# A change to a kernel

A Trainium2 kernel in raw Bass. Each change is traced through the code before it is run; then its result is given, and at the end why.

## The inputs

The reference program's inputs, by name, type and shape:

~~~text
x: float32 [2048, 128]
adj: float32 [2048, 2048]
L0_gnn_weight: float32 [257, 128]
L0_gnn_bias: float32 [128]
L0_ffn_hl_w: float32 [4, 32, 128]
L0_ffn_hl_b: float32 [4, 32]
L0_ffn_wq: float32 [4, 4, 32, 32]
L0_ffn_wk: float32 [4, 32, 32]
L0_ffn_wv: float32 [4, 32, 32]
L0_ffn_gate_w: float32 [4, 4, 128]
L0_ffn_gate_b: float32 [4, 4]
L0_ffn_ln_g: float32 [32]
L0_ffn_ln_b: float32 [32]
L0_ffn_fc1_w: float32 [32, 32]
L0_ffn_fc1_b: float32 [32]
L0_ffn_fc2_w: float32 [32, 32]
L0_ffn_fc2_b: float32 [32]
L0_ffn_fnorm_g: float32 [32]
L0_ffn_fnorm_b: float32 [32]
L0_ffn_fgate_w: float32 [4, 128]
~~~

## The kernel

This version passes the check below. Parts that the changes do not touch are left out, as marked.

~~~python
from contextlib import ExitStack
import concourse.bass as bass
from concourse import mybir
F32 = mybir.dt.float32
F32R = mybir.dt.float32r
BF16 = mybir.dt.bfloat16
ALU = mybir.AluOpType
ACT = mybir.ActivationFunctionType
AX = mybir.AxisListType.X
P = 128
S = 2048
H = 128
NH = 4
NE = 4
D = 32
NT = S // P
NG = 4
GT = NT // NG
GW = S // NG
GNN_EPS = 1e-5
# ... lines 21 to 26 left out
STEP_END = [max(i for i, (g, _) in enumerate(SLOTS) if g == gg) for gg in range(NG)]
STEP_START = [min(i for i, (g, _) in enumerate(SLOTS) if g == gg) for gg in range(NG)]
CHUNKS = [(g, c, e, j) for g in range(NG) for c in range(g + 1) for e in range(NE) for j in range(GT)]
NC = len(CHUNKS)
CHUNK_END = [max(i for i, ch in enumerate(CHUNKS) if ch[0] == gg) for gg in range(NG)]
CHUNK_START = [min(i for i, ch in enumerate(CHUNKS) if ch[0] == gg) for gg in range(NG)]
# ... lines 33 to 35 left out
PAIR_LAG = 3
# ... lines 37 to 44 left out
def turns_since(n, ring):
    return min(d for d in range(1, 2 * ring) if bank_of(n - d, ring) == bank_of(n, ring))
SW = 2
def plan_head():
    LEAD_SLOTS = 3
    pieces = []
    for i in range(NS + PAIR_LAG + 1):
        if i < NS:
            scores = [(("scores", i, e), i, SW * (slot_width(i) + (240 if slot_shift(*SLOTS[i]) or SLOTS[i][1] == GT * SLOTS[i][0] else 0)))
                      for e in range(NE)]
        else:
            scores = []
        pieces += scores[:3]
        if 1 <= i <= NS:
            pieces.append((("values", i - 1), i, 4 * slot_width(i - 1) + 190))
        pieces += scores[3:]
        done = i - PAIR_LAG - 1
        if done >= 0 and done % 2 == 0:
            pieces.append((("sums", done // 2), i, 4 * slot_width(done) + 190))
    cost = [chunk_width(g, c, j) + CHUNK_FIXED for g, c, _, j in CHUNKS]
    pace = sum(cost) / sum(width for _, _, width in pieces)
    for lead in range(CHUNK_END[0] + 1, NC):
        steps, n, behind = [], lead, 0.0
        slot_at = {}
        for piece, i, width in pieces:
            steps.append(piece)
            behind += width * pace
            while n < NC + lead and (behind > cost[n % NC] / 2 or piece is pieces[-1][0]):
                steps.append(("chunk", n))
                slot_at[n] = i
                behind -= cost[n % NC]
                n += 1
        if all(slot_at.get(CHUNK_END[g], 0) <= STEP_START[g] - LEAD_SLOTS for g in range(1, NG)):
            return lead, steps, slot_at
    raise ValueError("no lead is enough")
CHUNK_FIXED = 120
LEAD, HEAD_STEPS, CHUNK_SLOT = plan_head()
def build(nc, a, out):
    k_scratch = nc.dram_tensor("k_scratch", (2, NH, D, S), F32, kind="Internal").ap()
    q_scratch = nc.dram_tensor("q_scratch", (2, NH, NE, D, S), F32, kind="Internal").ap()
    sx_scratch = nc.dram_tensor("sx_scratch", (NH, D, S), F32, kind="Internal").ap()
    sum_scratch = nc.dram_tensor("sum_scratch", (NH, NE, S), F32, kind="Internal").ap()
    with ExitStack() as ctx:
        def sb(name, shape, dt=F32):
            return ctx.enter_context(nc.sbuf_tensor(name, shape, dt))
        t = {
            "ident": sb("ident", [P, P]),
            "mask_add": sb("mask_add", [P, GW]),
            "ident_bf": sb("ident_bf", [P, P], BF16),
            "mask_kq": sb("mask_kq", [P, P], BF16),
            "x1": sb("x1", [P, NT, H]),
            "xn": sb("xn", [P, NT, H]),
        }
        graph(nc, a, t)
        t["sxT"] = sb("sxT", [P, S])
        t["gate_w"] = sb("gate_w", [NH * NE, P])
        t["gate_b"] = sb("gate_b", [P, NH * NE])
        t["fc_w"] = sb("fc_w", [D, 2, P])
        t["fc_b"] = sb("fc_b", [P, 2])
        t["fgate_w"] = sb("fgate_w", [NH, P])
        for name in ("ln_g", "ln_b", "fnorm_g", "fnorm_b"):
            t[name] = sb(name, [P, D])
        t["v_all"] = sb("v_all", [P, NH, NT, D])
        t["heads_out"] = sb("heads_out", [P, NH, S])
        project(nc, a, t, k_scratch, q_scratch, sx_scratch)
# ... lines 110 to 127 stand in the diff
        def sem(name):
            return ctx.enter_context(nc.semaphore(name))
        adj = sb("adj", [P, NT, S])
        x = sb("x_in", [P, NT, H])
        xn = t["xn"]
        xnT = sb("xnT", [P, S])
        y = sb("y", [P, NT, H])
        copies = sb("copies", [P, COPY_RING, GW])
        junk = sb("junk", [P, 2, GW])
        accT = sb("accT", [P, GW])
        w12 = sb("w12", [P, 2, H])
        w3 = sb("w3", [P, H])
        bias = sb("bias", [P, 1])
        stats = sb("stats", [P, NT, 6])
        mean_var = sb("mean_var", [P, NT, 2])
        var_eps = sb("var_eps", [P, NT])
        std = sb("std", [P, NT])
        rstd = sb("rstd", [P, NT])
        edge_parts = sb("edge_parts", [P, NT, NG])
        edge = sb("edge", [P, NT])
        strips = [ctx.enter_context(nc.psum_tensor(f"strip{i}", [P, GW], F32)) for i in range(STRIP_RING)]
# ... lines 149 to 155 stand in the diff
        xnT_full, xnT_ready = sem("xnT_full"), sem("xnT_ready")
        y_full, y_ready = sem("y_full"), sem("y_ready")
        strip_full, strip_copied = sem("strip_full"), sem("strip_copied")
        strip_used, product_done = sem("strip_used"), sem("product_done")
        acc_step, acc_copied = sem("acc_step"), sem("acc_copied")
# ... lines 161 to 175 stand in the diff
            pool.memset(t["mask_add"][:], 0.0).then_inc(const_steps, 1)
            pool.memset(t["ident_bf"][:], 0.0).then_inc(const_steps, 1)
            pool.memset(t["mask_kq"][:], 0.0).then_inc(const_steps, 1)
            pool.wait_ge(const_steps, 4)
            for m in (t["ident"], t["ident_bf"]):
                pool.affine_select(out=m[:], in_=m[:], compare_op=ALU.not_equal, fill=1.0, base=0,
                                   pattern=[[-1, P]], channel_multiplier=1).then_inc(consts, 1)
            pool.affine_select(out=t["mask_add"][:, GW - P:GW], in_=t["mask_add"][:, GW - P:GW], compare_op=ALU.is_ge,
                               fill=NEG, base=0, pattern=[[-1, P]], channel_multiplier=1).then_inc(consts, 1)
            pool.affine_select(out=t["mask_kq"][:], in_=t["mask_kq"][:], compare_op=ALU.is_ge, fill=NEG, base=0,
                               pattern=[[1, P]], channel_multiplier=-1).then_inc(consts, 1)
        @block.vector
        def _(dve):
            chain = [0]
            def link(ins):
# ... lines 191 to 246 stand in the diff
            act.activation(std[:], var_eps[:], ACT.Sqrt).then_inc(std_ready, 1)
            for g in range(NG):
# ... lines 249 to 273 stand in the diff
            for g in range(NG):
                pe.wait_ge(xn_ready, g + 1)
                if g >= 2:
                    pe.wait_ge(xnT_ready, g - 1)
                for j in range(GT):
                    last = pe.transpose(acc[g % 2][:, P * j:P * j + P], xn[:, GT * g + j, :], t["ident"][:])
                last.then_inc(xnT_full, 1)
            pe.wait_ge(w_in, 48)
            for g in range(NG):
                pe.wait_ge(xnT_ready, g + 1)
                if g >= 2:
                    pe.wait_ge(y_ready, g - 1)
                for j in range(GT):
                    i = GT * g + j
                    last = pe.matmul(misc[g % 2][:, j, :], xnT[:, P * i:P * i + P], w12[:, 1, :],
                                     start=True, stop=True)
# ... lines 290 to 333 stand in the diff
            return ctx.enter_context(nc.sbuf_tensor(name, shape, dt))
        def sem(name):
            return ctx.enter_context(nc.semaphore(name))
        hl_w = sb("hl_w_in", [P, H])
        hl_wT = sb("hl_wT", [P, P])
        hl_b = sb("hl_b", [P, 1])
        kv_w = sb("kv_w", [D, 2, P])
        kv_wT = sb("kv_wT", [P, 2, P])
        q_w = sb("q_w", [P, NH, D])
        q_wT = sb("q_wT", [P, P])
        xnT = sb("xnT2", [P, S])
        sxT = t["sxT"]
        hi = sb("hi", [P, 3, GW], F32R)
        lo = sb("lo", [P, 3, GW], F32R)
        pt = [ctx.enter_context(nc.psum_tensor(f"pt{i}", [P, GW], F32)) for i in range(2)]
        pw = ctx.enter_context(nc.psum_tensor("pw", [P, 4, P], F32))
        pq = [ctx.enter_context(nc.psum_tensor(f"pq{i}", [P, GW], F32)) for i in range(3)]
        w_in = sem("project_w_in")
        wT_full, wT_ready, zeroed = sem("wT_full"), sem("wT_ready"), sem("zeroed")
        x_full, x_ready = sem("x_full"), sem("x_ready")
        sx_full, sx_ready = sem("sx_full"), sem("sx_ready")
        part_full, hi_ready, lo_ready, part_out = sem("part_full"), sem("hi_ready"), sem("lo_ready"), sem("part_out")
        hi_out = [sem(f"hi_out{i}") for i in range(3)]
        sx_out, late_w_in = sem("sx_out"), sem("late_w_in")
        v_full, v_ready = sem("v_full"), sem("v_ready")
        block = ctx.enter_context(nc.Block())
        PARTS = [("k", 0, g) for g in range(NG)] + [("q", n, g) for n in range(NH) for g in range(NG)]
        xnT_v = t["xn"]
        @block.sync
        def _(sp):
            sp.dma_start(hl_w[:], a["ffn_hl_w"].rearrange("n d h -> (n d) h")).then_inc(w_in, 16)
            sp.dma_start(hl_b[:], a["ffn_hl_b"].rearrange("n (d o) -> (n d) o", o=1)).then_inc(w_in, 16)
            sp.dma_start(kv_w[:, 0, :].rearrange("o (n d) -> o n d", n=NH),
                         a["ffn_wk"].rearrange("n o d -> o n d")).then_inc(w_in, 16)
            sp.dma_start(kv_w[:, 1, :].rearrange("o (n d) -> o n d", n=NH),
                         a["ffn_wv"].rearrange("n o d -> o n d")).then_inc(w_in, 16)
            sp.dma_start(q_w[:], a["ffn_wq"].rearrange("n e o d -> (e o) n d")).then_inc(w_in, 16)
            sp.dma_start(t["gate_w"][:], a["ffn_gate_w"].rearrange("n e f -> (n e) f")).then_inc(late_w_in, 16)
            sp.dma_start(t["fgate_w"][:], a["ffn_fgate_w"]).then_inc(late_w_in, 16)
            for name in ("ln_g", "ln_b", "fnorm_g", "fnorm_b"):
                sp.dma_start(t[name][:], a["ffn_" + name].partition_broadcast(P)).then_inc(late_w_in, 16)
            sp.dma_start(t["gate_b"][:], a["ffn_gate_b"].rearrange("n e -> (n e)").partition_broadcast(P))\
                .then_inc(late_w_in, 16)
            for n in range(NH):
                rows = slice(D * n, D * n + D)
                for k, layer in enumerate(("fc1", "fc2")):
                    sp.dma_start(t["fc_w"][:, k, rows], a[f"ffn_{layer}_w"]).then_inc(late_w_in, 16)
                    sp.dma_start(t["fc_b"][rows, k:k + 1],
                                 a[f"ffn_{layer}_b"].rearrange("(d o) -> d o", o=1)).then_inc(late_w_in, 16)
            sp.wait_ge(sx_ready, NG)
            sp.dma_start(sx_scratch.rearrange("n d s -> (n d) s"), sxT[:]).then_inc(sx_out, 16)
            for i, (what, n, g) in enumerate(PARTS):
                cols = slice(GW * g, GW * g + GW)
                for part, ready, src in ((0, hi_ready, hi), (1, lo_ready, lo)):
                    if what == "k":
                        dst = k_scratch[part].rearrange("n o s -> (n o) s")[:, cols]
                    else:
                        dst = q_scratch[part, n].rearrange("e o s -> (e o) s")[:, cols]
                    sp.wait_ge(ready, i + 1)
                    sp.dma_start(dst, src[:, i % 3, :].bitcast(F32)).then_inc(hi_out[i % 3], 16)
            sp.wait_ge(sx_out, 16)
            sp.wait_ge(late_w_in, 16 * (7 + 4 * NH))
            for i in range(3):
                sp.wait_ge(hi_out[i], 32 * len(range(i, len(PARTS), 3)))
        @block.tensor
        def _(pe):
            pe.wait_ge(w_in, 80)
            pe.transpose(pw[:, 0, :], hl_w[:], t["ident"][:])
            pe.transpose(pw[:, 1, 0:D], kv_w[:, 0, :], t["ident"][0:D, 0:D])
            pe.transpose(pw[:, 2, 0:D], kv_w[:, 1, :], t["ident"][0:D, 0:D])
            pe.transpose(pw[:, 3, :], q_w[:].rearrange("p n d -> p (n d)"), t["ident"][:]).then_inc(wT_full, 1)
            for g in range(NG):
                if g >= 2:
                    pe.wait_ge(x_ready, g - 1)
                for j in range(GT):
                    last = pe.transpose(pt[g % 2][:, P * j:P * j + P], xnT_v[:, GT * g + j, :], t["ident"][:])
                last.then_inc(x_full, 1)
            pe.wait_ge(wT_ready, 1)
            for g in range(NG):
# ... lines 413 to 415 left out
                pe.matmul(pt[g % 2][:], hl_wT[:], xnT[:, GW * g:GW * g + GW], start=True, stop=True).then_inc(sx_full, 1)
            for i, (what, n, g) in enumerate(PARTS):
# ... lines 418 to 420 left out
                cols = slice(GW * g, GW * g + GW)
                if what == "k":
                    last = pe.matmul(pq[i % 3][:], kv_wT[:, 0, :], sxT[:, cols], start=True, stop=True)
                else:
                    rows = slice(D * n, D * n + D)
                    last = pe.matmul(pq[i % 3][:], q_wT[rows, :], sxT[rows, cols], start=True, stop=True)
# ... lines 427 to 438 left out
        def _(act):
            for g in range(NG):
                act.wait_ge(x_full, g + 1)
                act.activation(xnT[:, GW * g:GW * g + GW], pt[g % 2][:], ACT.Copy).then_inc(x_ready, 1)
            for g in range(NG):
                act.wait_ge(sx_full, g + 1)
                act.activation(sxT[:, GW * g:GW * g + GW], pt[g % 2][:], ACT.Identity, bias=hl_b[:]).then_inc(sx_ready, 1)
            for i in range(len(PARTS)):
# ... lines 447 to 449 left out
                act.activation(hi[:, i % 3, :], pq[i % 3][:], ACT.Copy).then_inc(hi_ready, 1)
        @block.vector
        def _(dve):
# ... lines 453 to 456 left out
            for k in range(2):
                for n in range(NH):
                    rows = slice(D * n, D * n + D)
                    dve.tensor_copy(kv_wT[rows, k, rows], pw[rows, 1 + k, 0:D])
# ... lines 461 to 471 left out
def attend(nc, t, k_scratch, q_scratch, sx_scratch, sum_scratch):
    with ExitStack() as ctx:
        def sb(name, shape, dt=F32):
            return ctx.enter_context(nc.sbuf_tensor(name, shape, dt))
        def sem(name):
            return ctx.enter_context(nc.semaphore(name))
# ... lines 478 to 480 left out
        values = sb("values", [P, NT, D])
# ... lines 482 to 495 left out
        ones_ready, key_ones_ready = sem("ones_ready"), sem("key_ones_ready")
        keys_in = [sem(f"keys_in{c}") for c in range(NG)]
        values_in = [sem(f"values_in{c}") for c in range(NG)]
        queries_in = [sem(f"queries_in{g}") for g in range(NG)]
        keys_max_in = [sem(f"keys_max_in{c}") for c in range(NG)]
        features_in = sem("features_in")
        max_row_in = [sem(f"max_row_in{g}") for g in range(NG)]
        scores_full, scores_used = sem("scores_full"), sem("scores_used")
        probs_used = sem("probs_used")
        chunk_full, chunk_used, diagonal_seen = sem("chunk_full"), sem("chunk_used"), sem("diagonal_seen")
        row_max_ready, neg_ready, neg_maxT_ready = sem("row_max_ready"), sem("neg_ready"), sem("neg_maxT_ready")
        pair_ready, pair_summed = sem("pair_ready"), sem("pair_summed")
        out_used, sums_used = sem("out_used"), sem("sums_used")
        sums_out = [sem(f"sums_out{i}") for i in range(2)]
# ... lines 510 to 512 left out
        def load_keys(sp, h, c):
            for r, part in enumerate((0, 1, 0)):
                sp.dma_start(keys[D * r:D * r + D, GW * c:GW * c + GW].bitcast(F32),
                             k_scratch[part, h, :, GW * c:GW * c + GW]).then_inc(keys_in[c], 16)
        def load_keys_max(sp, h, c):
            for r, part in enumerate((0, 1, 0)):
                sp.dma_start(keys_max[D * r:D * r + D, GW * c:GW * c + GW].bitcast(F32),
                             k_scratch[part, h, :, GW * c:GW * c + GW]).then_inc(keys_max_in[c], 16)
        def load_queries(sp, h, g):
            for r, part in enumerate((0, 0, 1)):
# ... lines 523 to 537 left out
        def sp_head(sp, h, last):
            events = []
            for g in range(NG):
# ... lines 541 to 544 left out
                if not last:
                    events.append((step_end + 0.5, next_queries))
# ... lines 547 to 552 left out
                if not (last and g == NG - 1):
                    events.append((step_end + 0.9, feat))
# ... lines 555 to 558 left out
                events.append((step_end + PAIR_LAG + 1.0, sums_to_dram))
                if not last:
# ... lines 561 to 567 left out
                    events.append((slot + 0.4, next_keys))
                    events.append((slot + 1.6, next_values))
                for dh in (0, 1):
                    at = dh * NC + CHUNK_END[g]
                    if at >= LEAD and at < LEAD + NC and not (last and dh):
                        def row(dh=dh, g=g):
                            place_max_row(sp, (h + dh) * NG + g, g)
                        events.append((CHUNK_SLOT[at] + 0.7, row))
                if not last:
                    reader = max(n for n, ch in enumerate(CHUNKS) if ch[1] == g)
# ... lines 578 to 580 left out
                    events.append((CHUNK_SLOT[reader] + 0.3, next_keys_max))
            for _, do in sorted(events, key=lambda x: x[0]):
                do()
        @block.sync
        def _(sp):
# ... lines 586 to 666 left out
        def _(pe):
# ... lines 668 to 674 left out
        def act_sums(act, h, g):
            act.wait_ge(pair_summed, h * NPAIR + PAIR_CREDIT + STEP_END[g] // 2 + 1)
            act.wait_ge(sums_out[g % 2], h * (8 * NG) + g // 2 * 16 + 16)
            act.activation(sums_row[:, g % 2, :], sums[:], ACT.Copy).then_inc(sums_used, 1)
        def act_head(act, h):
            for i in range(NS + 1):
                if i < NS:
# ... lines 682 to 685 left out
                    for e in range(NE):
                        act.wait_ge(scores_full, (h * NS + i) * NE + e + 1)
                        act.activation(probs[:, i % NP_RING, e, 0:n], scores[bank_of(NE * i + e, SCORE_RING)][:, 0:n],
                                       ACT.Exp, scale=SCALE).then_inc(scores_used, 1)
# ... lines 690 to 693 left out
        def _(act):
# ... lines 695 to 699 left out
        def dve_chunk(dve, h, i):
# ... lines 701 to 707 left out
            if c < g:
                dve.reduce_max(chunk_max[:, GT * e + j, c:c + 1], chunk[bank_of(i, CHUNK_RING)][:, 0:n], AX).then_inc(chunk_used, 1)
            else:
                dve.wait_ge(chunk_used, h * NC + i - 1 + CHUNK_RING)
                dve.sem_inc(diagonal_seen, 1)
                dve.tensor_tensor_reduce(
                    out=masked_chunk[:, i % 2, 0:n], in0=chunk[bank_of(i, CHUNK_RING)][:, 0:n], in1=t["mask_add"][:, GW - n:GW], scale=1.0,
                    scalar=-BIG, op0=ALU.add, op1=ALU.max, accum_out=chunk_max[:, GT * e + j, c:c + 1]).then_inc(chunk_used, 1)
            if i % NC == CHUNK_END[g]:
# ... lines 717 to 719 left out
                dve.reduce_max(row_max[:], chunk_max[:, :, 0:g + 1], AX).then_inc(row_max_ready, 1)
# ... lines 721 to 723 left out
                dve.tensor_scalar(neg_max[:, 0:NE * GT], row_max[:], -1.0, None, ALU.mult).then_inc(neg_ready, 1)
# ... lines 725 to 729 left out
        def dve_step_end(dve, h, g):
            dve.wait_ge(probs_used, h * NS + NP_RING + STEP_END[g] + 1)
            dve.wait_ge(features_in, h * (64 * NG) + 64 * (g + 1))
            cols = slice(GW * g, GW * g + GW)
            place = (t["heads_out"][:, h, cols] if isinstance(h, int) else
                     t["heads_out"][:, bass.ds(h, 1), cols].rearrange("p a s -> p (a s)"))
            dve.scalar_tensor_tensor(out=place, in0=features[:], scalar=0.0, in1=outT[:],
                                     op0=ALU.not_equal, op1=ALU.mult).then_inc(out_used, 1)
        def dve_head(dve, h, last):
            for what, n, *_ in HEAD_STEPS:
                if what == "chunk" and not (last and n >= NC):
                    dve_chunk(dve, h, n)
                elif what == "values" and n in STEP_END:
                    dve_step_end(dve, h, STEP_END.index(n))
        @block.vector
        def _(dve):
# ... lines 746 to 755 left out
        def pool_head(pool, h):
            for pair in range(NPAIR):
# ... lines 758 to 763 left out
                pool.tensor_tensor(pair_probs[:, pair % 2, :, 0:n], probs[:, i % NP_RING, :, apart:apart + n],
                                   probs[:, (i + 1) % NP_RING, :, 0:n], ALU.add).then_inc(pair_ready, 1)
        @block.gpsimd
        def _(pool):
# ... lines 768 to 773 left out
def finish(nc, a, t, sum_scratch, out):
    JN = GT * NH
    with ExitStack() as ctx:
        def sb(name, shape, dt=F32):
            return ctx.enter_context(nc.sbuf_tensor(name, shape, dt))
        def sem(name):
            return ctx.enter_context(nc.semaphore(name))
# ... lines 781 to 815 left out
        s = {n: sem(n) for n in names}
# ... lines 817 to 824 left out
        def _(pe):
            ident = t["ident"][:]
            pe.transpose(banks[0][:, 0:NH * NE], t["gate_w"][:], t["ident"][0:NH * NE, 0:NH * NE])
            pe.transpose(banks[0][:, 128:128 + D], t["fc_w"][:, 0, :], t["ident"][0:D, 0:D])
            pe.transpose(banks[0][:, 256:256 + D], t["fc_w"][:, 1, :], t["ident"][0:D, 0:D])
            pe.transpose(banks[0][:, 384:384 + NH], t["fgate_w"][:], t["ident"][0:NH, 0:NH]).then_inc(s["wT_full2"], 1)
            pe.wait_ge(s["wT_ready2"], 1)
            pe.wait_ge(s["sums_in_sem"], 16)
            for i in range(NT):
                last = pe.transpose(banks[7][:, NH * NE * i:NH * NE * i + NH * NE], sums_in[:, P * i:P * i + P],
                                    t["ident"][0:NH * NE, 0:NH * NE])
# ... lines 836 to 841 left out
            for g in range(NG):
# ... lines 843 to 845 left out
                for j in range(GT):
                    last = pe.transpose(banks[4 + g][:, P * j:P * j + P], logitsT[:, g, P * j:P * j + P], ident)
                last.then_inc(s["tok_full"], 1)
            for u in range(NT):
                pe.wait_ge(s["heads_used"], u - 3) if u >= 4 else pe.wait_ge(s["logits_ready"], u + 1)
                for n in range(NH):
                    last = pe.transpose(banks[u % 4][:, P * n:P * n + P], t["heads_out"][:, n, P * u:P * u + P], ident)
                last.then_inc(s["heads_full"], 1)
            for g in range(NG):
                pe.wait_ge(s["shift_ready"], g + 1)
                for j in range(GT):
                    i = GT * g + j
                    last = pe.transpose(banks[4 + g][:, P * j:P * j + P], t["sxT"][:, P * i:P * i + P], ident)
                last.then_inc(s["feat_full"], 1)
            for g in range(NG):
                pe.wait_ge(s["fx_ready"], g + 1)
                for j in range(GT):
                    last = pe.transpose(banks[g][:, P * j:P * j + P],
                                        fx[:, g, NH * j:NH * j + NH, :].rearrange("p n d -> p (n d)"), ident)
# ... lines 865 to 871 left out
            for g in range(NG):
                pe.wait_ge(s["fc_out_ready"], g + 1)
                for j in range(GT):
                    last = pe.transpose(banks[4 + g][:, P * j:P * j + P], fc_out[:, g, P * j:P * j + P], ident)
                last.then_inc(s["back_full"], 1)
            for g in range(NG):
                pe.wait_ge(s["fout_ready"], g + 1)
                for j in range(GT):
                    last = pe.transpose(banks[g][:, P * j:P * j + P],
                                        fx[:, g, NH * j:NH * j + NH, :].rearrange("p n d -> p (n d)"), ident)
# ... lines 882 to 889 left out
        def _(act):
            def stage(waits, done, do):
                for g in range(NG):
                    for w in waits:
                        act.wait_ge(s[w], g + 1)
                    do(g).then_inc(s[done], 1)
            stage(["logits_full"], "logits_ready",
                  lambda g: act.activation(logitsT[:, g, :], banks[g][:], ACT.Copy))
# ... lines 898 to 901 left out
            stage(["vare1_ready"], "std1_ready",
                  lambda g: act.activation(small["std1"][:, g], small["vare1"][:, g], ACT.Sqrt))
            stage(["fxT_full"], "fxT_ready", lambda g: act.activation(fxT[:, g, :], banks[g][:], ACT.Copy))
            stage(["fc1_full"], "hidden_ready",
                  lambda g: act.activation(hidden[:, g, :], banks[4 + g][:], ACT.Relu, bias=t["fc_b"][:, 0:1]))
            stage(["centred2_ready", "var1_ready"], "square2_ready",
                  lambda g: act.activation(square[:, g], centred[:, g], ACT.Square))
            stage(["vare2_ready"], "std2_ready",
                  lambda g: act.activation(small["std2"][:, g], small["vare2"][:, g], ACT.Sqrt))
            stage(["foutT_full", "masked_ready2"], "foutT_ready",
                  lambda g: act.activation(hidden[:, g, :], banks[g][:], ACT.Copy))
# ... lines 913 to 915 left out
        def _(dve):
            def stage(waits, done, do):
                for g in range(NG):
                    for w in waits:
                        dve.wait_ge(s[w], g + 1)
                    do(g).then_inc(s[done], 1)
            def norm(k, source, bank0):
                stage([source[1]], f"sum{k}_ready", lambda g: dve.reduce_sum(small[f"sum{k}"][:, g], source[0](g), AX))
                stage([f"sum{k}_ready"], f"centred{k}_ready", lambda g: dve.scalar_tensor_tensor(
                    out=centred[:, g], in0=spread(small[f"sum{k}"][:, g], D), scalar=-1.0 / D, in1=source[0](g),
                    op0=ALU.mult, op1=ALU.add))
                stage([f"square{k}_ready"], f"var{k}_ready",
                      lambda g: dve.reduce_sum(small[f"var{k}"][:, g], square[:, g], AX))
                stage([f"var{k}_ready"], f"vare{k}_ready", lambda g: dve.tensor_scalar(
                    small[f"vare{k}"][:, g], small[f"var{k}"][:, g], 1.0 / D, FFN_EPS, ALU.mult, ALU.add))
                stage([f"std{k}_ready"], f"rstd{k}_ready",
                      lambda g: dve.reciprocal(small[f"rstd{k}"][:, g], small[f"std{k}"][:, g]))
                stage([f"rstd{k}_ready"] + (["scaled1_ready"] if k == 2 else []), f"normed{k}_ready",
                      lambda g: dve.tensor_tensor(normed[:, g], centred[:, g], spread(small[f"rstd{k}"][:, g], D), ALU.mult))
# ... lines 935 to 938 left out
            for e in range(NE):
                rows = slice(D * e, D * e + D)
                dve.tensor_copy(gate_wT[rows, :, e:NE * NE:NE],
                                banks[0][rows, 0:NH * NE].rearrange("p (n l) -> p n l", n=NH))
            for k in range(2):
                for n in range(NH):
                    rows = slice(D * n, D * n + D)
                    dve.tensor_copy(fc_wT[rows, k, rows], banks[0][rows, 128 * (k + 1):128 * (k + 1) + D])
            dve.tensor_copy(fgate_wT[:], banks[0][:, 384:384 + NH]).then_inc(s["wT_ready2"], 1)
            dve.wait_ge(s["sums_full"], 1)
            dve.reciprocal(inv_sums[:].rearrange("p g k e -> p (g k e)"),
                           banks[7][:, 0:NT * NH * NE]).then_inc(s["inv_ready"], 1)
# ... lines 951 to 954 left out
            stage(["tok_full"], "parts_ready", lambda g: dve.tensor_tensor(
                logit_parts[:, g], parts(g), inv_sums[:, g].unsqueeze(2).to_broadcast([P, JN, NE, NE]), ALU.mult))
            stage(["parts_ready"], "logit0_ready",
                  lambda g: dve.reduce_sum(gate["gate_logit0"][:, g], logit_parts[:, g], AX))
            stage(["logit0_ready"], "logit_ready", lambda g: dve.tensor_tensor(
                gate["gate_logit"][:, g].rearrange("p (j n) e -> p j (n e)", n=NH),
                gate["gate_logit0"][:, g].rearrange("p (j n) e -> p j (n e)", n=NH),
                t["gate_b"][:].unsqueeze(1).to_broadcast([P, GT, NH * NE]), ALU.add))
            stage(["logit_ready"], "gmax_ready",
                  lambda g: dve.reduce_max(small["gate_max"][:, g], gate["gate_logit"][:, g], AX))
            stage(["gmax_ready"], "shift_ready", lambda g: dve.tensor_tensor(
                gate["gate_shift"][:, g], gate["gate_logit"][:, g], spread(small["gate_max"][:, g], NE), ALU.subtract))
            stage(["gexp_ready"], "gsum_ready",
                  lambda g: dve.reduce_sum(small["gate_sum"][:, g], gate["gate_exp"][:, g], AX))
            stage(["gsum_ready"], "ginv_ready",
                  lambda g: dve.reciprocal(small["gate_inv"][:, g], small["gate_sum"][:, g]))
            stage(["ginv_ready"], "share0_ready", lambda g: dve.tensor_tensor(
                gate["gate_share0"][:, g], gate["gate_exp"][:, g], spread(small["gate_inv"][:, g], NE), ALU.mult))
            stage(["share0_ready"], "share_ready", lambda g: dve.tensor_tensor(
                gate["gate_share"][:, g], gate["gate_share0"][:, g], inv_sums[:, g], ALU.mult))
            for u in range(NT):
# ... lines 976 to 981 left out
                dve.tensor_tensor(shared[:, u % 2], banks[u % 4][:].rearrange("p (k d) -> p k d", d=D),
                                  spread(share, D), ALU.mult).then_inc(s["heads_used"], 1)
                dve.wait_ge(s["heads_used"], u + 1)
                dve.reduce_sum(mixed[:, g, NH * j:NH * j + NH, :],
                               shared[:, u % 2].rearrange("p (n e) d -> p n d e", n=NH), AX).then_inc(s["mixed_ready"], 1)
            for g in range(NG):
                dve.wait_ge(s["feat_full"], g + 1)
                dve.wait_ge(s["mixed_ready"], GT * g + GT)
                dve.tensor_tensor(resid[:, g], pairs(banks[4 + g]), mixed[:, g], ALU.add).then_inc(s["resid_ready"], 1)
            norm(1, (lambda g: resid[:, g], "resid_ready"), None)
            stage(["fxT_ready"], "nonzero_ready",
                  lambda g: dve.tensor_scalar(nonzero[:, g, :], fxT[:, g, :], 0.0, None, ALU.not_equal))
            stage(["hidden_ready", "nonzero_ready"], "masked_ready2",
                  lambda g: dve.tensor_tensor(hidden_m[:, g, :], hidden[:, g, :], nonzero[:, g, :], ALU.mult))
            stage(["fc2_full"], "fc2_masked", lambda g: dve.scalar_tensor_tensor(
                out=logitsT[:, g, :], in0=banks[g][:], scalar=t["fc_b"][:, 1:2], in1=nonzero[:, g, :],
                op0=ALU.add, op1=ALU.mult))
            stage(["fc2_masked"], "fc_out_ready",
                  lambda g: dve.tensor_tensor(fc_out[:, g, :], logitsT[:, g, :], fxT[:, g, :], ALU.add))
            norm(2, (lambda g: pairs(banks[4 + g]), "back_full"), None)
            def ologits(g):
                return banks[4 + g][:, 0:GT * NH].rearrange("p (j n) -> p j n", n=NH)
            stage(["olog_full"], "omax_ready", lambda g: dve.reduce_max(tiny["out_max"][:, g], ologits(g), AX))
            stage(["omax_ready"], "oshift_ready", lambda g: dve.tensor_tensor(
                ogate["out_shift"][:, g], ologits(g), spread(tiny["out_max"][:, g], NH), ALU.subtract))
            stage(["oexp_ready"], "osum_ready", lambda g: dve.reduce_sum(tiny["out_sum"][:, g], ogate["out_exp"][:, g], AX))
            stage(["osum_ready"], "oinv_ready", lambda g: dve.reciprocal(tiny["out_inv"][:, g], tiny["out_sum"][:, g]))
            stage(["oinv_ready"], "oshare_ready", lambda g: dve.tensor_tensor(
                ogate["out_share"][:, g], ogate["out_exp"][:, g], spread(tiny["out_inv"][:, g], NH), ALU.mult))
            stage(["oshare_ready"], "gated_ready", lambda g: dve.tensor_tensor(
                resid[:, g], fx[:, g],
                spread(ogate["out_share"][:, g].rearrange("p j n -> p (j n)"), D), ALU.mult))
        @block.gpsimd
        def _(pool):
            def stage(waits, done, do):
                for g in range(NG):
                    for w in waits:
                        pool.wait_ge(s[w], g + 1)
                    do(g).then_inc(s[done], 1)
            for k, (scale, shift), last in ((1, ("ln_g", "ln_b"), "fx_ready"), (2, ("fnorm_g", "fnorm_b"), "fout_ready")):
                stage([f"normed{k}_ready"], f"scaled{k}_ready",
                      lambda g: pool.tensor_tensor(scaled[:, g], normed[:, g], each(t[scale][:]), ALU.mult))
                stage([f"scaled{k}_ready"] + (["fxT_full"] if k == 2 else []), last,
                      lambda g: pool.tensor_tensor(fx[:, g], scaled[:, g], each(t[shift][:]), ALU.add))
            stage(["gated_ready"], "result_ready", lambda g: pool.tensor_tensor(
                mixed[:, g], resid[:, g], t["x1"][:, GT * g:GT * g + GT, :].rearrange("p j (n d) -> p (j n) d", d=D),
                ALU.add))
        @block.sync
        def _(sp):
            sp.dma_start(sums_in[:], sum_scratch.rearrange("n e s -> (n e) s")).then_inc(s["sums_in_sem"], 16)
            rows = out.rearrange("(g j p) f -> g p j f", j=GT, p=P)
            for g in range(NG):
                sp.wait_ge(s["result_ready"], g + 1)
                sp.dma_start(rows[g], mixed[:, g].rearrange("p (j n) d -> p j (n d)", j=GT)).then_inc(s["result_out"], 16)
            sp.wait_ge(s["result_out"], 16 * NG)
_INS = ['x', 'adj', 'L0_gnn_weight', 'L0_gnn_bias', 'L0_ffn_hl_w', 'L0_ffn_hl_b', 'L0_ffn_wq', 'L0_ffn_wk', 'L0_ffn_wv', 'L0_ffn_gate_w', 'L0_ffn_gate_b', 'L0_ffn_ln_g', 'L0_ffn_ln_b', 'L0_ffn_fc1_w', 'L0_ffn_fc1_b', 'L0_ffn_fc2_w', 'L0_ffn_fc2_b', 'L0_ffn_fnorm_g', 'L0_ffn_fnorm_b', 'L0_ffn_fgate_w']
# ... lines 1038 to 1052 left out
~~~

## The check

Each version is built for the chip and then run in the instruction-level simulator with its race detector on. The run must end, and the outputs must be finite and agree with the reference within bounds. A version can fail by a data race, a semaphore race, a deadlock, NaN or inf, wrong values, a read of memory that it has not written, or a refusal by the build. The simulator fills memory that was never written with NaN and refuses most reads of bytes that still belong to an earlier tile.

## Change 1, to the kernel above

~~~diff
--- before.py
+++ after.py
@@ -110,18 +110,12 @@
         attend(nc, t, k_scratch, q_scratch, sx_scratch, sum_scratch)
         finish(nc, a, t, sum_scratch, out)
 def graph(nc, a, t):
-    UNITS, GROUP_END = [], []
+    UNITS = [(g, c) for g in range(NG) for c in range(NT)]
+    SHELLS = []
     for g in range(NG):
-        for c in range(NT):
-            UNITS.append((g, c, True))
-            if c // GT == g:
-                UNITS += [(g2, c, False) for g2 in range(g)]
-        GROUP_END.append(len(UNITS) - 1)
+        SHELLS += [(g, c) for c in range(g, NG)] + [(r, g) for r in range(g + 1, NG)]
     STRIP_RING, COPY_RING = 4, 6
-    operands = [u for u, x in enumerate(UNITS) if x[2]]
-    operand_no = {u: n for n, u in enumerate(operands)}
-    PRODUCTS = [u for u, (g, c, op) in enumerate(UNITS) if not op or c // GT <= g]
-    product_no = {u: n for n, u in enumerate(PRODUCTS)}
+    AHEAD = 2
     with ExitStack() as ctx:
         def sb(name, shape, dt=F32):
             return ctx.enter_context(nc.sbuf_tensor(name, shape, dt))
@@ -149,7 +143,13 @@
         acc = [ctx.enter_context(nc.psum_tensor(f"acc{i}", [P, GW], F32)) for i in range(2)]
         misc = [ctx.enter_context(nc.psum_tensor(f"misc{i}", [P, GT, P], F32)) for i in range(2)]
         x_in, w_in = sem("x_in_sem"), sem("w_in")
-        adj_in = [sem(f"adj_in{g}") for g in range(NG)]
+        first_in = [sem(f"first_in{c}") for c in range(NG)]
+        right_in = [None] + [sem(f"right_in{g}") for g in range(1, NG)]
+        below_in = [sem(f"below_in{c}") for c in range(NG - 1)]
+        def block_in(g, c):
+            if g == 0:
+                return first_in[c], 16
+            return (right_in[g], 16 * (NG - g)) if c >= g else (below_in[c], 16 * (NG - 1 - c))
         consts, const_steps = sem("consts"), sem("const_steps")
         dve_chain = sem("dve_chain")
         var_ready, std_ready, xn_ready = sem("var_ready"), sem("std_ready"), sem("xn_ready")
@@ -161,15 +161,16 @@
         h_full, h_used = sem("h_full"), sem("h_used")
         x1_stats = sem("x1_stats")
         block = ctx.enter_context(nc.Block())
-        adj_v = a["adj"].rearrange("(i p) j -> i p j", p=P)
+        adj_v = a["adj"].rearrange("(i p) j -> p i j", p=P)
         @block.sync
         def _(sp):
             sp.dma_start(x[:], a["x"].rearrange("(i p) d -> p i d", p=P)).then_inc(x_in, 16)
             sp.dma_start(w12[:], a["gnn_weight"][0:2 * H, :].rearrange("(k p) d -> p k d", p=P)).then_inc(w_in, 16)
             sp.dma_start(w3[:], a["gnn_weight"][2 * H, :].partition_broadcast(P)).then_inc(w_in, 16)
             sp.dma_start(bias[:], a["gnn_bias"].rearrange("(p o) -> p o", o=1)).then_inc(w_in, 16)
-            for i in range(NT):
-                sp.dma_start(adj[:, i, :], adj_v[i]).then_inc(adj_in[i // GT], 16)
+            for g, c in SHELLS:
+                rows, cols = slice(GT * g, GT * g + GT), slice(GW * c, GW * c + GW)
+                sp.dma_start(adj[:, rows, cols], adj_v[:, rows, cols]).then_inc(block_in(g, c)[0], 16)
         @block.gpsimd
         def _(pool):
             pool.memset(t["ident"][:], 0.0).then_inc(const_steps, 1)
@@ -191,56 +192,67 @@
                 chain[0] += 1
                 ins.then_inc(dve_chain, 1)
                 dve.wait_ge(dve_chain, chain[0])
-            def norm(src, dst, done):
-                for i in range(NT):
+            def stats_of(src, tiles):
+                for i in tiles:
                     last = dve.bn_stats(stats[:, i, :], src[:, i, :])
                 link(last)
-                for i in range(NT):
+                for i in tiles:
                     last = dve.bn_aggr(mean_var[:, i, :], stats[:, i, :])
                 link(last)
-                dve.tensor_scalar(var_eps[:], mean_var[:, :, 1], GNN_EPS, None, ALU.add).then_inc(var_ready, 1)
+                some = slice(tiles[0], tiles[-1] + 1)
+                dve.tensor_scalar(var_eps[:, some], mean_var[:, some, 1], GNN_EPS, None, ALU.add).then_inc(var_ready, 1)
+            def normalise(src, dst, tiles, done):
                 dve.wait_ge(std_ready, done)
-                link(dve.reciprocal(rstd[:], std[:]))
-                for i in range(NT):
+                some = slice(tiles[0], tiles[-1] + 1)
+                link(dve.reciprocal(rstd[:, some], std[:, some]))
+                for i in tiles:
                     last = dve.tensor_scalar(dst[:, i, :], src[:, i, :], mean_var[:, i, 0:1], rstd[:, i:i + 1],
                                              ALU.subtract, ALU.mult)
                     if i % GT == GT - 1:
                         last.then_inc(xn_ready, 1)
             dve.wait_ge(x_in, 16)
-            norm(x, xn, 1)
+            stats_of(x, range(NT))
+            normalise(x, xn, range(NT), 1)
             for g in range(NG):
                 dve.wait_ge(y_full, g + 1)
                 dve.tensor_copy(y[:, GT * g:GT * g + GT, :], misc[g % 2][:]).then_inc(y_ready, 1)
             def product(u):
-                g, c, operand = UNITS[u]
-                n = product_no[u]
-                if operand:
-                    dve.wait_ge(strip_copied, operand_no[u] + 1)
-                    strip = copies[:, operand_no[u] % COPY_RING, :]
-                else:
-                    dve.wait_ge(strip_full, u + 1)
-                    strip = strips[u % STRIP_RING][:]
-                if n >= 2:
-                    dve.wait_ge(product_done, n - 1)
+                g, c = UNITS[u]
+                if c // GT > g and c % GT == 0:
+                    dve.wait_ge(*block_in(c // GT, g))
+                dve.wait_ge(strip_copied, u + 1)
+                if u >= 2:
+                    dve.wait_ge(product_done, u - 1)
                 dve.tensor_tensor_reduce(
-                    out=junk[:, n % 2, :], in0=strip, in1=adj[:, c, GW * g:GW * g + GW], scale=1.0, scalar=0.0,
-                    op0=ALU.mult, op1=ALU.add, accum_out=edge_parts[:, c, g:g + 1]).then_inc(product_done, 1)
-            for u, (g, c, _) in enumerate(UNITS):
-                if u in product_no:
-                    product(u)
-                if u in GROUP_END:
-                    gg = GROUP_END.index(u)
-                    dve.wait_ge(h_full, gg + 1)
-                    dve.tensor_tensor(t["x1"][:, GT * gg:GT * gg + GT, :], misc[gg % 2][:],
-                                      x[:, GT * gg:GT * gg + GT, :], ALU.add).then_inc(h_used, 1)
-            dve.wait_ge(product_done, len(PRODUCTS))
-            dve.wait_ge(h_used, NG)
-            link(dve.reduce_sum(edge[:], edge_parts[:], AX))
-            for i in range(NT):
-                last = dve.scalar_tensor_tensor(out=t["x1"][:, i, :], in0=w3[:], scalar=edge[:, i:i + 1],
-                                                in1=t["x1"][:, i, :], op0=ALU.mult, op1=ALU.add)
-            link(last)
-            norm(t["x1"], xn, 2)
+                    out=junk[:, u % 2, :], in0=copies[:, u % COPY_RING, :], in1=adj[:, c, GW * g:GW * g + GW],
+                    scale=1.0, scalar=0.0, op0=ALU.mult, op1=ALU.add,
+                    accum_out=edge_parts[:, c, g:g + 1]).then_inc(product_done, 1)
+            def add_x(g):
+                dve.wait_ge(h_full, g + 1)
+                dve.tensor_tensor(t["x1"][:, GT * g:GT * g + GT, :], misc[g % 2][:],
+                                  x[:, GT * g:GT * g + GT, :], ALU.add).then_inc(h_used, 1)
+            def add_edge(g):
+                tiles = range(GT * g, GT * g + GT)
+                dve.wait_ge(product_done, NT * (NG - 1) + tiles[-1] + 1)
+                dve.wait_ge(h_used, g + 1)
+                link(dve.reduce_sum(edge[:, tiles[0]:tiles[-1] + 1], edge_parts[:, tiles[0]:tiles[-1] + 1, :], AX))
+                for i in tiles:
+                    last = dve.scalar_tensor_tensor(out=t["x1"][:, i, :], in0=w3[:], scalar=edge[:, i:i + 1],
+                                                    in1=t["x1"][:, i, :], op0=ALU.mult, op1=ALU.add)
+                link(last)
+                stats_of(t["x1"], tiles)
+            for u, (g, c) in enumerate(UNITS):
+                product(u)
+                if c == GT and g:
+                    add_x(g - 1)
+                if g == NG - 1 and c % GT == GT - 1 and c < NT - 1:
+                    add_edge(c // GT)
+                    if c // GT:
+                        normalise(t["x1"], xn, range(c + 1 - 2 * GT, c + 1 - GT), c // GT + 1)
+            normalise(t["x1"], xn, range(NT - 2 * GT, NT - GT), NG)
+            add_x(NG - 1)
+            add_edge(NG - 1)
+            normalise(t["x1"], xn, range(NT - GT, NT), NG + 1)
         @block.scalar
         def _(act):
             act.wait_ge(var_ready, 1)
@@ -249,25 +261,26 @@
                 act.wait_ge(xnT_full, g + 1)
                 act.activation(xnT[:, GW * g:GW * g + GW], acc[g % 2][:], ACT.Copy).then_inc(xnT_ready, 1)
             act.wait_ge(w_in, 48)
-            for u, (g, c, operand) in enumerate(UNITS):
-                if operand:
-                    n = operand_no[u]
-                    act.wait_ge(strip_full, u + 1)
-                    if n >= COPY_RING:
-                        act.wait_ge(acc_step, n - COPY_RING + 1)
-                        before = [product_no[v] for v in PRODUCTS
-                                  if UNITS[v][2] and operand_no[v] <= n - COPY_RING]
-                        if before:
-                            act.wait_ge(product_done, max(before) + 1)
-                    act.activation(copies[:, n % COPY_RING, :], strips[u % STRIP_RING][:],
-                                   ACT.Copy).then_inc(strip_copied, 1)
-                    if c == NT - 1:
-                        act.wait_ge(acc_step, n + 1)
-                        if g:
-                            act.wait_ge(h_full, g)
-                        act.activation(accT[:], acc[g % 2][:], ACT.Identity, bias=bias[:]).then_inc(acc_copied, 1)
-            act.wait_ge(var_ready, 2)
-            act.activation(std[:], var_eps[:], ACT.Sqrt).then_inc(std_ready, 1)
+            def copy_acc(g):
+                act.wait_ge(acc_step, NT * (g + 1))
+                if g:
+                    act.wait_ge(h_full, g)
+                act.activation(accT[:], acc[g % 2][:], ACT.Identity, bias=bias[:]).then_inc(acc_copied, 1)
+            for u, (g, c) in enumerate(UNITS):
+                act.wait_ge(strip_full, u + 1)
+                if u >= COPY_RING:
+                    act.wait_ge(acc_step, u - COPY_RING + 1)
+                    act.wait_ge(product_done, u - COPY_RING + 1)
+                act.activation(copies[:, u % COPY_RING, :], strips[u % STRIP_RING][:], ACT.Copy).then_inc(strip_copied, 1)
+                if g and c == AHEAD - 1:
+                    copy_acc(g - 1)
+                if g == NG - 1 and c % GT == GT - 2 and c > GT:
+                    rows = slice(c + 2 - 2 * GT, c + 2 - GT)
+                    act.wait_ge(var_ready, c // GT + 1)
+                    act.activation(std[:, rows], var_eps[:, rows], ACT.Sqrt).then_inc(std_ready, 1)
+            copy_acc(NG - 1)
+            act.wait_ge(var_ready, NG + 1)
+            act.activation(std[:, NT - GT:NT], var_eps[:, NT - GT:NT], ACT.Sqrt).then_inc(std_ready, 1)
         @block.tensor
         def _(pe):
             pe.wait_ge(consts, 4)
@@ -290,44 +303,39 @@
                 last.then_inc(y_full, 1)
             pe.wait_ge(y_ready, NG)
             def transposes(u):
-                g, c, _ = UNITS[u]
+                g, c = UNITS[u]
+                if c % GT == 0:
+                    pe.wait_ge(*block_in(g, c // GT))
                 if u >= STRIP_RING:
-                    v = u - STRIP_RING
-                    if UNITS[v][2]:
-                        pe.wait_ge(strip_copied, operand_no[v] + 1)
-                    else:
-                        pe.wait_ge(product_done, product_no[v] + 1)
+                    pe.wait_ge(strip_copied, u - STRIP_RING + 1)
                 for j in range(GT):
                     last = pe.transpose(strips[u % STRIP_RING][:, P * j:P * j + P],
                                         adj[:, GT * g + j, P * c:P * c + P], t["ident"][:])
                 last.then_inc(strip_full, 1)
-            def products(u):
-                g, c, operand = UNITS[u]
-                if operand:
-                    n = operand_no[u]
-                    if c == 0:
-                        if g >= 2:
-                            pe.wait_ge(acc_copied, g - 1)
-                        pe.matmul(acc[g % 2][:], w12[:, 0, :], xnT[:, GW * g:GW * g + GW], start=True, stop=False)
-                    pe.wait_ge(strip_copied, n + 1)
-                    pe.matmul(acc[g % 2][:], y[:, c, :], copies[:, n % COPY_RING, :], start=False,
-                              stop=(c == NT - 1)).then_inc(acc_step, 1)
-                    if c == NT - 1:
-                        pe.wait_ge(acc_copied, g + 1)
-                        if g >= 2:
-                            pe.wait_ge(h_used, g - 1)
-                        for j in range(GT):
-                            last = pe.transpose(misc[g % 2][:, j, :], accT[:, P * j:P * j + P], t["ident"][:])
-                        last.then_inc(h_full, 1)
-            AHEAD = 2
+            def transpose_acc(g):
+                pe.wait_ge(acc_copied, g + 1)
+                if g >= 2:
+                    pe.wait_ge(h_used, g - 1)
+                for j in range(GT):
+                    last = pe.transpose(misc[g % 2][:, j, :], accT[:, P * j:P * j + P], t["ident"][:])
+                last.then_inc(h_full, 1)
+            def product(u):
+                g, c = UNITS[u]
+                if c == 0:
+                    if g >= 2:
+                        pe.wait_ge(acc_copied, g - 1)
+                    pe.matmul(acc[g % 2][:], w12[:, 0, :], xnT[:, GW * g:GW * g + GW], start=True, stop=False)
+                pe.wait_ge(strip_copied, u + 1)
+                pe.matmul(acc[g % 2][:], y[:, c, :], copies[:, u % COPY_RING, :], start=False,
+                          stop=(c == NT - 1)).then_inc(acc_step, 1)
+                if g and c == AHEAD:
+                    transpose_acc(g - 1)
             for u in range(len(UNITS) + AHEAD):
                 if u < len(UNITS):
-                    g, c, operand = UNITS[u]
-                    if operand and c == 0:
-                        pe.wait_ge(adj_in[g], 16 * GT)
                     transposes(u)
                 if u >= AHEAD:
-                    products(u - AHEAD)
+                    product(u - AHEAD)
+            transpose_acc(NG - 1)
 def project(nc, a, t, k_scratch, q_scratch, sx_scratch):
     with ExitStack() as ctx:
         def sb(name, shape, dt=F32):
~~~

### Trace

1. The hunks in order.
- Schedule constants: UNITS becomes 64 pairs (g, c), SHELLS lists 16 adj blocks, AHEAD=2 moves up.
- Semaphores: `adj_in` becomes `first_in[4]`, `right_in[1..3]` and `below_in[0..2]`, with `block_in`.
- SP: adj arrives in [128, 4, 512] blocks.
- DVE: `norm` splits into `stats_of` and `normalise`. Products read only `copies`. `add_x` and `add_edge` run per group.
- ACT: `copy_acc` is delayed and Sqrt is sliced.
- PE: waits are per block, and `transpose_acc` is delayed. Banks stay strips 4, acc 2, misc 2.

2. Do the semaphore totals match the DMAs? SHELLS for g=0 gives (0,0)..(0,3),(1,0),(2,0),(3,0). For g=1 it gives (1,1),(1,2),(1,3),(2,1),(3,1). For g=2 it gives (2,2),(2,3),(3,2), and for g=3 it gives (3,3). That is 16 blocks, each once.
- `first_in[c]` gets 16.
- `right_in[1]` gets 48, `right_in[2]` 32, `right_in[3]` 16, which match 16*(NG-g).
- `below_in[0]` gets 48, `[1]` 32, `[2]` 16, which match 16*(NG-1-c).

Every wait asks for the full total. The Trainium skill (DMA page) warns that a partial count can be met by mixed increments of several DMAs; a full total cannot. The source and destination are both [128,4,512], in 2 KiB runs and disjoint. Six more semaphores are used.

3. Does PE read adj only after arrival? `transposes(u)` reads rows of block g and columns of block c//GT. It waits `block_in(g, c // GT)` at c=0,4,8,12. Unit (1,4) waits `right_in[1]`>=48, and (3,0) waits `below_in[0]`>=48. All 16 blocks are waited on before the block ends.

4. Does DVE read adj blocks it never waits for? The product reads block (c//GT, g).
- Below the diagonal (c=4, g=0) it waits `block_in(1,0)` itself.
- On the diagonal, PE waited for the same block for this unit. The order passes through strip_full and strip_copied.
- Above it, such as unit (2,4), block (1,2) is read. PE waited for it at unit (1,8), an earlier unit whose strip_copied count is already covered.

Closed in all three cases.

5. Coverage of the sum: the copy for (g,c) holds adj[r, i] with i in tile c and r in group g, and in1 holds adj[i, r]. The result goes to `edge_parts[:, c, g:g + 1]`. The 64 units fill the 16 by 4 array, so no column stays unwritten.

6. Rings. `copies` has 6 slots: unit 6 reuses slot 0 and waits acc_step>=1 and product_done>=1, which are matmul 0 and product 0. Unit 30 waits for 25 of each, which covers unit 24, and unit 63 waits for 58, which covers 57. Strips have 4 banks: transposes(4) waits strip_copied>=1. Both readers of a strip are now only ACT, so dropping the DVE wait on strip use loses nothing. `junk` has 2 slots: product u waits product_done>=u-1, hence product u-2.

7. Can the delayed accumulator copy hang? Take g=1. ACT copies unit 17, then `copy_acc(0)` waits acc_step>=16. PE issues product(15) in iteration 17, after transposes(17), which needs strip_copied>=14. Product(15) needs strip_copied>=16. Both come before ACT stops. PE reaches `transpose_acc(0)` after product(18), in iteration 20. It needs strip_copied>=19 and acc_copied>=1; ACT supplies the second in copy_acc(0) and the first after leaving it. Transposes(20) needs 17. DVE takes `add_x(0)` after product 20, whose copy needs product_done>=15. No cycle arises.

8. Accumulator banks. Product (2,0) restarts acc[0] after acc_copied>=1; product (3,0) restarts acc[1] after acc_copied>=2. While ACT reads acc[(g-1)%2], PE writes acc[g%2], a different bank. start=True clears has_written bits of the whole bank per the Trainium skill's PSUM page, but no second group shares an acc bank; the transposes interleaved with it use strips and misc. Opening acc[0] and acc[1] follows `xnT_ready` waits through group 3.

9. misc and accT. `transpose_acc(2)` waits h_used>=1, given by add_x(0) at unit (1,4); `transpose_acc(3)` waits h_used>=2, given at (2,4). `copy_acc(g)` overwrites accT only after h_full>=g, which is the previous transpose. Early use of misc for y ends with y_ready>=4. The bank read by add_x(g-1) is rewritten only by transpose_acc(g+1).

10. Last group, interleaved normalisation.
- DVE unit (3,3): add_edge(0) waits product_done>=52, and u=51 has just been issued. h_used>=1 holds. It raises var_ready to 2.
- ACT unit (3,6): rows 0..3, waits var_ready>=2, raises std_ready to 2. DVE needed only copies up to (3,3).
- DVE (3,7): add_edge(1) waits 56 and raises var_ready to 3. Then normalise of range(0,4) waits std_ready>=2.
- ACT (3,10): rows 4..7, var_ready>=3, std_ready 3.
- DVE (3,11): add_edge(2), product_done>=60, h_used>=3 from add_x(2) at (3,4). var_ready is 4. Normalise of 4..7 waits 3.
- ACT (3,14): rows 8..11, var_ready>=4, std_ready 4. DVE after the loop normalises 8..11 with 4.
- add_x(3) waits h_full>=4. ACT's copy_acc(3) needs acc_step>=64 only. PE then transposes.
- add_edge(3) waits 64 and h_used>=4. var_ready 5, std_ready 5, range(12,16) with done 5.

Counts agree, and ACT's wait on DVE always refers to a DVE unit whose copies are already made.

11. Same-engine hazards on DVE. The Trainium skill (VectorE page) says DRAIN does not make read-after-write safe without a semaphore. `link` sits after the edge reduce, after the x1 updates, after bn_stats, after bn_aggr and after the reciprocal. var_eps reaches ACT through var_ready. x1 from add_x is guarded by h_used>=g+1. edge_parts is guarded by product_done. The linked increment is on the last op of each run, and the DVE queue is in-order.

12. Write-after-read across engines. Could ACT overwrite std while DVE still reads it? The first reciprocal reads std whole but is linked long before var_ready reaches 2. Later slices are disjoint. xn is rewritten after the PE transposes, which precede y_full>=4. mean_var tiles 0..3 are rewritten only after the first normalise. xn_ready goes to 8, but its only printed graph waits ask for at most 4.

13. Operands: `var_eps[:, some]` and `mean_var[:, some, 1]` are both [128,4]; edge [128,4] comes from [128,4,4]. w3 arrives before PE's w_in>=48 wait, which precedes y_full. All new DVE inputs start at partition 0. No SBUF tensor grows.

14. Weighing: no place ended in a fault. The riskiest new access is DVE reading an adj block while other blocks are arriving; `dve.wait_ge(*block_in(c // GT, g))` closes the lower triangle and strip_copied the rest. The second risk, a loop among ACT, DVE and PE in group 3, closes with the counts in step 10. The forecast is that the version passes.

Verdict before the run: it passes the check (chance of passing: 92 in 100).

### Result

The version passed the check.

## Why change 1 passed

A near version failed with a data race:

~~~text
RaceCondition: Single-core race (core 0)
READ(std) without proper synchronization with prior op WRITE(std) which is Activation instruction #77, but this READ is only synchronized with Activation instructions through #75.
Prior Instruction I-743 : ACT Activation wait:S[var_ready]>=4 out=[dt.float32@std_set+8:[[16, 128], [1, 4]]] in=[dt.float32@var_eps_set+8:[[16, 128], [1, 4]], 0, 1, 0] func=ActivationFunctionType.Sqrt  update:S[std_ready]++1
Current Instruction I-433 : DVE Reciprocal wait:S[std_ready]>=4 out=[dt.float32@rstd_set+8:[[16, 128], [1, 4]]] in=[dt.float32@std_set+8:[[16, 128], [1, 4]]]  update:S[dve_chain]++1
~~~

From that version to this one (the hunks that bear on the fault; 4 others are left out):

~~~diff
--- before.py
+++ after.py
@@ -274,8 +280,6 @@
                     act.activation(std[:, rows], var_eps[:, rows], ACT.Sqrt).then_inc(std_ready, 1)
             copy_acc(NG - 1)
-            for g in (NG - 2, NG - 1):
-                rows = slice(GT * g, GT * g + GT)
-                act.wait_ge(var_ready, g + 2)
-                act.activation(std[:, rows], var_eps[:, rows], ACT.Sqrt).then_inc(std_ready, 1)
+            act.wait_ge(var_ready, NG + 1)
+            act.activation(std[:, NT - GT:NT], var_eps[:, NT - GT:NT], ACT.Sqrt).then_inc(std_ready, 1)
         @block.tensor
         def _(pe):
~~~

The place easiest to break is the hand-over of `std` slices from ACT to DVE, counted by `std_ready`. ACT must write each slice once, in the order of DVE's counts. The first whole-array Sqrt makes 1. The loop's condition `c % GT == GT - 2 and c > GT` holds at c = 6, 10 and 14, writing rows 0..3, 4..7 and 8..11 and making 2, 3 and 4. The tail then writes only `std[:, NT - GT:NT]` and makes 5. DVE waits for 1 to 5 in the same order.

The near version's tail ran `for g in (NG - 2, NG - 1):`, so rows 8..11 were written again, needing only `var_ready` >= 4. DVE's Reciprocal of those rows waits `std_ready` >= 4, which the loop's write already meets. The message names exactly this pair: I-743 writes `std_set+8`, and I-433 reads it, synchronized only through Activation #75 while the write is #77. In the printed loop, the copy of unit 63 and `copy_acc(3)` both stand between the loop's last Sqrt and the tail. If the near loop is the same, #75 is that copy, which DVE also waited for through `strip_copied`, and the loop's Sqrt is #74. The extra increment would also let `std_ready` >= 5 pass before rows 12..15 are written (not run).

The deciding rule comes from the message: a wait orders a read only after the writes its count covers. Change 1 also replaces the four `adj_in` semaphores by ten. Each new wait asks for the full total of its semaphore, so none can pass on a partial sum.

On a chip. No chip run of this version is shown, and a pass in the simulator leaves that open.

The trace in hindsight. One statement in step 10 is false: `copy_acc(3)` does not need `acc_step` >= 64 only, since it also waits `h_full` >= 3. That wait is met by `transpose_acc(2)`, which PE issues after product (3,2), so the forecast is unharmed. Step 10 decided it: it lists each Sqrt slice with its `var_ready` wait and `std_ready` value, ending at 5. Step 12 adds that the later slices are disjoint, which is the property the near version lacked, though the trace never named a repeated slice as the danger. Step 14 ranked the `adj` block reads as riskiest; they are closed by steps 2 to 4. The result settles, for the simulator, the three-engine ordering of step 7 and the grouped DMA totals of step 2. No step rested on left-out lines or on a guess.

To carry over. When a whole-array stage is split into slices handed over by one counting semaphore, list every producer trip in the loop and in the tail. Check that each slice is written once and that the consumer's count names that very write.
